# A change to a kernel

A Trainium2 kernel in raw Bass. Each change is traced through the code before it is run; then its result is given, and at the end why.

## The inputs

From the reference program:

~~~python
kernel_name = 'mk_flamingo_gated_d1_seqx_r4_e62d9c'
~~~

The reference program's inputs, by name, type and shape:

~~~text
x: float32 [32, 128, 256]
ctx_1024: float32 [32, 128, 256]
g_xattn: float32 [1]
g_ffn: float32 [1]
L0_xattn_Wt: float32 [128, 128]
L0_xattn_Wp: float32 [128, 128]
L0_xattn_Wg: float32 [128, 128]
L0_xattn_Wz: float32 [8, 16, 16]
L0_xattn_gamma: float32 [128]
L0_xattn_beta: float32 [128]
L0_ffn_Wq: float32 [512, 256]
L0_ffn_keys: float32 [4, 128, 2, 64]
L0_ffn_down_embed: float32 [4096, 256]
L0_ffn_up_embed: float32 [4096, 256]
L0_ffn_Wg: float32 [1024, 256]
L0_ffn_Wu: float32 [1024, 256]
L0_ffn_Wd: float32 [256, 1024]
~~~

## The kernel

This version passes the check below. Parts that the changes do not touch are left out, as marked.

~~~python
from collections import namedtuple
from contextlib import ExitStack
import concourse.bass as bass
from concourse import mybir
F32 = mybir.dt.float32
BF16 = mybir.dt.bfloat16
I32 = mybir.dt.int32
U16 = mybir.dt.uint16
ALU = mybir.AluOpType
ACT = mybir.ActivationFunctionType
AX_X = mybir.AxisListType.X
P = 128
TOPK = 8
# ... lines 14 to 23 stand in the diff
def hold(eng, sem):
    eng.sem_inc(sem, 1)
class Chain:
    def __init__(self, eng, sem, held):
        self.eng, self.sem, self.held = eng, sem, held
        self.n, self.beside = 0, None
    def did(self, instruction):
        instruction.then_inc(self.sem, 1)
        self.n += 1
    def settle(self):
        if self.beside:
            self.beside()
        need(self.eng, self.sem, self.n)
# ... lines 37 to 39 left out
def gated_block(nc, x, ctx, attn_w, cols, wq, keys_t, table, last_row, wg_t, wu_t, wd_t,
                consts, iota8, CG, out):
    B, _, D = x.shape
    HEADS = keys_t.shape[1] // 2
    NH2 = 2 * HEADS
    KN = wq.shape[0]
    NKEYS = keys_t.shape[2]
# ... lines 47 to 79 stand in the diff
        def bank(name):
            return stack.enter_context(nc.psum_tensor(name, [P, 512], F32))
        def sem(name):
            return stack.enter_context(nc.semaphore(name))
        attn_sb = sb("attn_sb", [P, 4, P])
        wzt_sb = sb("wzt_sb", [P, P])
        cols_sb = sb("cols_sb", [P, 4])
        gains = sb("gains", [P, 2])
        gain_gamma = sb("gain_gamma", [P, 1])
        gain_beta = sb("gain_beta", [P, 1])
        wk_sb = sb("wk_sb", [P, KT, NH2 * NKEYS])
        wg_sb = sb("wg_sb", [P, KT, INTER])
        wu_sb = sb("wu_sb", [P, KT, INTER])
        wd_sb = sb("wd_sb", [P, PARTS, D])
        consts_sb = sb("consts_sb", [P, 2, P])
        iota_sb = sb("iota_sb", [P, TOPK], U16)
        ident = consts_sb[:, 0, :]
        group_mean = consts_sb[:, 1, :]
        wp_attn, wg_attn, wt_attn, wz_attn = (attn_sb[:, k, :] for k in range(4))
        last_sb = sb("last_sb", [P, 2 * D])
# ... lines 100 to 117 stand in the diff
        sc = sb("sc", [P, 32])
        top = sb("top", [P, NH2, TOPK])
        top_ix = sb("top_ix", [P, NH2, TOPK], U16)
        pair_sum = sb("pair_sum", [P, HEADS, TOPK, TOPK])
        best = sb("best", [P, HEADS, TOPK])
        best_ix = sb("best_ix", [P, SLOTS], U16)
# ... lines 124 to 127 left out
        picked = sb("picked", [P, NH2 * TOPK, TOPK], BF16)
        key_no = sb("key_no", [P, NH2 * TOPK])
        prob = sb("prob", [P, SLOTS])
        clamped = sb("clamped", [P, SLOTS])
        exp_sum = sb("exp_sum", [P, HEADS])
        exp_inv = sb("exp_inv", [P, HEADS])
# ... lines 134 to 150 stand in the diff
        cols_loaded = sem("cols_loaded")
        keys_loaded = sem("keys_loaded")
# ... lines 153 to 159 stand in the diff
        wzt_ready = sem("wzt_ready")
        wk_ps_ready = sem("wk_ps_ready")
        wk_ready = sem("wk_ready")
        attn_steps = sem("attn_steps")
        ffn_steps = sem("ffn_steps")
        dve_held = sem("dve_held")
        pool_held = sem("pool_held")
# ... lines 167 to 173 stand in the diff
        xc_used = sem("xc_used")
        affine_ready = sem("affine_ready")
# ... lines 176 to 183 stand in the diff
        gathered = [sem(f"gathered{g}") for g in range(RING)]
        dots_ready = sem("dots_ready")
        silu_ready = sem("silu_ready")
        w_ready = sem("w_ready")
# ... lines 188 to 207 stand in the diff
                need(sp, xc_used, i - 1)
                sp.dma_start(x_sb[:, i % 2, :], x[i, :, :]).then_inc(x_loaded[i % 2], 16)
# ... lines 210 to 216 stand in the diff
            sp.dma_start(wq_sb, wq).then_inc(keys_loaded, 16)
            load(1)
            sp.dma_start(wg_sb[:, :, :], wg_t).then_inc(mlp_loaded, 16)
# ... lines 220 to 234 stand in the diff
                pool.memset(rows[:, GS * g:GS * (g + 1), :], 0.0).then_inc(rows_cleared, 1)
            pool.wait_ge(rows_cleared, RING)
            for c in range(B):
                pool.wait_ge(idx_ready, c + 1)
                for g in range(GROUPS):
                    n = GROUPS * c + g
                    need(pool, rows_used, n - RING + 1)
                    hold(pool, pool_held)
                    for j in range(GS):
                        pool.indirect_dma_start(
                            rows[:, GS * (n % RING) + j, :], None, table,
                            bass.IndirectOffsetOnAxis(ap=idx[:, c % 2, GS * g + j:GS * g + j + 1], axis=0),
                            bounds_check=LAST - 1, oob_is_err=False).then_inc(gathered[n % RING], 16)
        @block.vector
        def _(dve):
            attn_chain = Chain(dve, attn_steps, dve_held)
            ffn_chain = Chain(dve, ffn_steps, dve_held)
# ... lines 252 to 260 left out
            def normed(chain, src, k):
                mean, half_var = mv[:, k, 0:1], sc[:, 8 * k:8 * k + 1]
                rstd = sc[:, 8 * k + 1:8 * k + 2]
# ... lines 264 to 272 left out
            sum_g, mean_g = sc[:, 16:17], sc[:, 17:18]
            dm, q_var, half_att2, half_var_x, rs_x = (sc[:, k:k + 1] for k in range(18, 23))
            scale_x, shift_x = sc[:, 23:24], sc[:, 24:25]
            def norm_x(i):
                dve.wait_ge(x_loaded[i % 2], 32 * (i // 2 + 1))
                mean, rstd = normed(attn_chain, x_sb[:, i % 2, :], 0)
# ... lines 279 to 298 stand in the diff
                dve.scalar_tensor_tensor(out=q_var, in0=dm, scalar=dm, in1=var_c, op0=ALU.mult,
                                         op1=ALU.add).then_inc(q_ready, 1)
                k = (ATT_SCALE * CG) ** 2 / 2
                attn_chain.did(dve.tensor_scalar(half_att2, sum_g, sum_g, k, ALU.mult, ALU.mult))
# ... lines 303 to 309 stand in the diff
                dve.wait_ge(affine_ready, i + 1)
                attn_chain.did(dve.scalar_tensor_tensor(out=shift_x, in0=scale_x, scalar=mean_g, in1=gain_beta[:, :],
                                                        op0=ALU.mult, op1=ALU.subtract))
            def residual(i):
# ... lines 314 to 342 stand in the diff
                    top[:, 0:HEADS, :].unsqueeze(3).broadcast_to([P, HEADS, TOPK, TOPK]),
                    top[:, HEADS:NH2, :].unsqueeze(2).broadcast_to([P, HEADS, TOPK, TOPK]), ALU.add))
                ffn_chain.settle_apart()
                sums = pair_sum[:, :, :, :].rearrange("p h a b -> p h (a b)")
                for hd in range(HEADS):
                    made = dve.max(best[:, hd, :], sums[:, hd, :])
                ffn_chain.did(made)
                ffn_chain.settle_apart()
                for hd in range(HEADS):
                    made = dve.max_index(best_ix[:, TOPK * hd:TOPK * (hd + 1)], best[:, hd, :], sums[:, hd, :])
                ffn_chain.did(made)
                dve.tensor_tensor(shifted[:, :, :], best[:, :, :], best[:, :, 0:1].broadcast_to([P, HEADS, TOPK]),
                                  ALU.subtract).then_inc(shift_ready, 1)
            def decode(i):
                ffn_chain.settle()
                ffn_chain.did(dve.tensor_scalar(rank[:, 0:SLOTS], best_ix[:, :], 3, None, ALU.logical_shift_right))
                ffn_chain.did(dve.tensor_scalar(rank[:, SLOTS:2 * SLOTS], best_ix[:, :], TOPK - 1, None, ALU.bitwise_and))
                ffn_chain.settle()
                ffn_chain.did(dve.tensor_tensor(onehot[:, :, :],
                                            rank[:, :].unsqueeze(2).broadcast_to([P, NH2 * TOPK, TOPK]),
# ... lines 363 to 369 stand in the diff
                                            ALU.mult))
                ffn_chain.settle()
                ffn_chain.did(dve.tensor_reduce(key_no[:, :], picked[:, :, :], AX_X, ALU.add))
                ffn_chain.settle()
                dve.scalar_tensor_tensor(out=idx[:, i % 2, :], in0=key_no[:, 0:SLOTS], scalar=float(NKEYS),
                                         in1=key_no[:, SLOTS:2 * SLOTS], op0=ALU.mult, op1=ALU.add).then_inc(idx_ready, 1)
            def shares(i):
# ... lines 377 to 391 left out
                ffn_chain.settle()
            def dot(c, s):
                n = GROUPS * c + s // GS
                if s % GS == 0:
                    need(dve, dots_ready, n)
# ... lines 397 to 404 stand in the diff
                c, g = divmod(n, GROUPS)
# ... lines 406 to 521 stand in the diff
            def silu_dots(n):
# ... lines 523 to 529 stand in the diff
                need(act, rows_used, n + 1 - DIAGS)
                for j in range(0 if g == 0 else 1, GS + 1):
                    made = act.activation(diag[:, n % DIAGS, j - 1, :] if j else diag_last[:, :], ident, ACT.Copy,
                                          scale=w[:, c % 2, GS * g + j:GS * g + j + 1])
# ... lines 534 to 645 stand in the diff
                    place = NH2 * kt + ph
                    made = pe.matmul(wk_banks[place // 4][:, NKEYS * (place % 4):NKEYS * (place % 4 + 1)],
# ... lines 648 to 688 stand in the diff
    from concourse import mybir as _mybir
    from concourse.bass_utils import run_bass_kernel_spmd
    a = {k: np.asarray(v) for k, v in inputs.items()}
# ... lines 692 to 695 left out
    kt = d // c
# ... lines 697 to 730 left out
~~~

## The check

Each version is built for the chip and then run in the instruction-level simulator with its race detector on. The run must end, and the outputs must be finite and agree with the reference within bounds. A version can fail by a data race, a semaphore race, a deadlock, NaN or inf, wrong values, a read of memory that it has not written, or a refusal by the build. The simulator fills memory that was never written with NaN and refuses most reads of bytes that still belong to an earlier tile.

## Change 1, to the kernel above

~~~diff
--- before.py
+++ after.py
@@ -14,10 +14,14 @@
 EPS = 1e-5
 ATT_SCALE = 0.125
 MINUS_GUESS = float(0x5F3759DF - (1 << 22) - (1 << 31))
-BATCH = 4
-NORM_X, PRODUCTS, SUMS, MEANS, VAR, AFFINE, RESIDUAL = range(1, 8)
-NORM_H, TURN, SIMS, TOPS, PAIRS, DECODE, SHARES = 0, 0, 1, 2, 3, 4, 5
-ADD_EXPERTS = 2
+PAIR = 2
+NORM_X, GZ, PRODUCT, COPY_GZ, SUMS, MEANS, SPREAD, VAR, AFFINE, SCALE_Z, RESIDUAL = (
+    -28, -28, -26, -26, -24, -23, -21, -21, -19, -18, -17)
+NORM_H, TURN, COPY_HT, SIMS, TOPS, PAIRS, EXPS, DECODE, SHARES = -15, -14, -12, (-11, -10), (-9, -8), -6, -5, -5, -2
+SILU, WEIGH, DIAG, MERGE = 1, 1, 2, 3
+UP, UP_SILU, GATE = (-1, 4, 7, 12), 2, 2
+DOWN, FINISH = (16, 20), (18, 22)
+FOLD = -22
 def need(eng, sem, value):
     if value > 0:
         eng.wait_ge(sem, value)
@@ -47,33 +51,44 @@
     INTER = wg_t.shape[2]
     KT = D // P
     PARTS = INTER // P
+    FILLS = len(UP)
     SLOTS = HEADS * TOPK
     GS = 4
     GROUPS = SLOTS // GS
     EXPERTS = table.shape[0]
     LAST = EXPERTS - 1
-    RING = 8
-    DIAGS = 3
-    X1S = 12
-    BATCHES = B // BATCH
-    assert GROUPS == PARTS == 8 and B % BATCH == 0
-    up_at, down_at = {}, {}
-    for b in range(BATCHES):
-        begin = GROUPS * (BATCH * b + 2) + 2
-        for q in range(PARTS):
-            up_at[begin + (4 * q if b + 1 < BATCHES else 3 * q // 2)] = b, q
-        for t in range(BATCH):
-            down_at[GROUPS * (BATCH * b + 6) + 1 + 2 * t if b + 1 < BATCHES else GROUPS * B - 2 + t] = BATCH * b + t
-    assert len(up_at) == BATCHES * PARTS and len(down_at) == B
+    RING = 12
+    DIAGS = 4
+    X1S = 6
+    HS = 3
+    SUMS_AT_ONCE = 2
+    PAIRS_OF = B // PAIR
+    assert GROUPS == PARTS == 8 and B % PAIR == 0 and FILLS * PAIR == PARTS
+    BEGIN, END = NORM_X, GROUPS * B + FINISH[1] + 1
+    def tile_at(t, place):
+        i, rest = divmod(t - place, GROUPS)
+        return i if rest == 0 and 0 <= i < B else None
+    def part_at(t, later):
+        for q in range(FILLS):
+            b, rest = divmod(t - UP[q] - later, GROUPS * PAIR)
+            if rest == 0 and 0 <= b < PAIRS_OF:
+                return b, q
+        return None
+    def end_at(t, places):
+        for k in range(PAIR):
+            b, rest = divmod(t - places[k], GROUPS * PAIR)
+            if rest == 0 and 0 <= b < PAIRS_OF:
+                return PAIR * b + k
+        return None
+    def group_at(t, later):
+        return t - later if 0 <= t - later < GROUPS * B else None
     a_fill = {}
-    for seg in range(GROUPS * B):
-        if seg == 0:
-            a_fill["turn", 0] = len(a_fill)
-        if seg % GROUPS == TURN and seg // GROUPS + 1 < B:
-            a_fill["turn", seg // GROUPS + 1] = len(a_fill)
-        if seg in up_at:
-            a_fill["gate", up_at[seg]] = len(a_fill)
-    assert len(a_fill) == B + BATCHES * PARTS
+    for t in range(BEGIN, END):
+        if part_at(t, 0) is not None:
+            a_fill["gate", part_at(t, 0)] = len(a_fill)
+        if tile_at(t, TURN) is not None:
+            a_fill["turn", tile_at(t, TURN)] = len(a_fill)
+    assert len(a_fill) == B + FILLS * PAIRS_OF
     with ExitStack() as stack:
         def sb(name, shape, dt=F32):
             return stack.enter_context(nc.sbuf_tensor(name, shape, dt))
@@ -100,18 +115,19 @@
         x_sb = sb("x_sb", [P, 2, D])
         ctx_sb = sb("ctx_sb", [P, 2, D])
         x1 = sb("x1", [P, X1S, D])
-        h = sb("h", [P, 2, D])
-        ht = sb("ht", [P, 2, KT, BATCH * P])
+        h = sb("h", [P, HS, D])
+        ht = sb("ht", [P, 2, KT, PAIR * P])
         idx = sb("idx", [P, 2, SLOTS], I32)
         pv = sb("pv", [P, 2, SLOTS + 1])
-        dots = sb("dots", [P, 2, SLOTS + 1])
+        dots = sb("dots", [P, HS, SLOTS + 1])
         silu = sb("silu", [P, 2, SLOTS + 1])
         w = sb("w", [P, 2, SLOTS + 1])
         xn = sb("xn", [P, D])
-        g_copy = sb("g_copy", [P, D])
-        y_sb = sb("y_sb", [P, D])
+        gz_copy = sb("gz_copy", [P, 2, 2 * D])
+        y_sb = sb("y_sb", [P, 2, D])
         att_out = sb("att_out", [P, D])
-        products = sb("products", [P, GS, D])
+        products = sb("products", [P, GS, D], BF16)
+        last_product = sb("last_product", [P, D], BF16)
         bn = sb("bn", [P, 3, 6])
         mv = sb("mv", [P, 2, 2])
         rowstats = sb("rowstats", [P, 3])
@@ -134,17 +150,16 @@
         rows = sb("rows", [P, RING * GS, 2 * D])
         diag = sb("diag", [P, DIAGS, GS, P])
         diag_last = sb("diag_last", [P, P])
-        mlp_m = sb("mlp_m", [P, 2 * PARTS, BATCH * P])
-        wq_sb = mlp_m[0:KN, 0:NH2 * D // (BATCH * P), :].rearrange("p a b -> p (a b)").rearrange("p (a b) -> p a b", b=D)
-        keys_sb = mlp_m[0:KN, PARTS:PARTS + NH2 * NKEYS // (BATCH * P), :].rearrange("p a b -> p (a b)").rearrange(
+        mlp_m = sb("mlp_m", [P, 2, PARTS, PAIR * P])
+        wq_sb = mlp_m[0:KN, 0, :, :].rearrange("p a b -> p (a b)").rearrange("p (a b) -> p a b", b=D)
+        keys_sb = mlp_m[0:KN, 1, 0:NH2 * NKEYS // (PAIR * P), :].rearrange("p a b -> p (a b)").rearrange(
             "p (a b) -> p a b", b=NKEYS)
         ps_p = bank("ps_p")
         ps_gz = bank("ps_gz")
         ps_sim = [bank("ps_sim0"), bank("ps_sim1")]
         ps_a = bank("ps_a")
         ps_u = bank("ps_u")
-        ps_g = bank("ps_g")
-        ps_m = bank("ps_m")
+        ps_sum = [bank("ps_sum0"), bank("ps_sum1")]
         STAT = D
         x_loaded = [sem("x_loaded0"), sem("x_loaded1")]
         attn_loaded = sem("attn_loaded")
@@ -153,7 +168,7 @@
         last_loaded = sem("last_loaded")
         mlp_loaded = sem("mlp_loaded")
         consts_loaded = sem("consts_loaded")
-        stored = [sem("stored0"), sem("stored1")]
+        stored = [sem(f"stored{k}") for k in range(X1S)]
         gains_ready = sem("gains_ready")
         setup_dve = sem("setup_dve")
         wzt_ps_ready = sem("wzt_ps_ready")
@@ -167,7 +182,7 @@
         xn_ready = sem("xn_ready")
         gz_ready = sem("gz_ready")
         p_ready = sem("p_ready")
-        g_copied = sem("g_copied")
+        gz_copied = sem("gz_copied")
         stats_ready = sem("stats_ready")
         avg_ready = sem("avg_ready")
         q_ready = sem("q_ready")
@@ -176,8 +191,8 @@
         att_ready = sem("att_ready")
         x1_ready = sem("x1_ready")
         h_ready = sem("h_ready")
-        s_ready = sem("s_ready")
-        s_taken = sem("s_taken")
+        s_ready = [sem("s_ready0"), sem("s_ready1")]
+        s_taken = [sem("s_taken0"), sem("s_taken1")]
         idx_ready = sem("idx_ready")
         shift_ready = sem("shift_ready")
         exp_ready = sem("exp_ready")
@@ -188,20 +203,21 @@
         diag_ready = sem("diag_ready")
         rows_cleared = sem("rows_cleared")
         rows_used = sem("rows_used")
-        experts_added = sem("experts_added")
         a_ready = sem("a_ready")
         a_taken = sem("a_taken")
         u_ready = sem("u_ready")
         u_taken = sem("u_taken")
-        m_ready = sem("m_ready")
+        down_ready = sem("down_ready")
         finished = sem("finished")
         block = stack.enter_context(nc.Block())
         def x1_of(i):
             return x1[:, i % X1S, :]
-        def ht_of(i):
-            return ht[:, i // BATCH % 2, :, P * (i % BATCH):P * (i % BATCH + 1)]
+        def sum_of(i):
+            return ps_sum[i % SUMS_AT_ONCE][:, 0:D]
+        def stat_of(a, b):
+            return ps_p[:, STAT + a:STAT + b]
         def mlp_part(b, q):
-            return mlp_m[:, PARTS * (b % 2) + q, :]
+            return mlp_m[:, b % 2, 2 * q:2 * q + 2, :].rearrange("p a b -> p (a b)")
         @block.sync
         def _(sp):
             def load(i):
@@ -210,7 +226,7 @@
                 sp.dma_start(ctx_sb[:, i % 2, :], ctx[i, :, :]).then_inc(x_loaded[i % 2], 16)
             def store(i):
                 sp.wait_ge(finished, i + 1)
-                sp.dma_start(out[i, :, :], x1_of(i)).then_inc(stored[i % 2], 16)
+                sp.dma_start(out[i, :, :], x1_of(i)).then_inc(stored[i % X1S], 16)
             load(0)
             sp.dma_start(attn_sb[:, :, :], attn_w).then_inc(attn_loaded, 16)
             sp.dma_start(keys_sb, keys_t).then_inc(keys_loaded, 16)
@@ -220,15 +236,15 @@
             sp.dma_start(wu_sb[:, :, :], wu_t).then_inc(mlp_loaded, 16)
             sp.dma_start(wd_sb[:, :, :], wd_t).then_inc(mlp_loaded, 16)
             sp.dma_start(last_sb[:, :], last_row).then_inc(last_loaded, 16)
-            load(2)
-            load(3)
-            for seg in range(GROUPS * (B + 1)):
-                if seg % GROUPS == SUMS and seg // GROUPS + 4 < B:
-                    load(seg // GROUPS + 4)
-                if seg - 1 in down_at:
-                    store(down_at[seg - 1])
-            for k in range(2):
-                sp.wait_ge(stored[k], 16 * (B // 2))
+            for t in range(BEGIN, END + 2):
+                i = tile_at(t, SUMS)
+                if i is not None and i + 2 < B:
+                    load(i + 2)
+                i = end_at(t, FINISH)
+                if i is not None:
+                    store(i)
+            for k in range(X1S):
+                sp.wait_ge(stored[k], 16 * len(range(k, B, X1S)))
         @block.gpsimd
         def _(pool):
             for g in range(RING):
@@ -279,20 +295,22 @@
                 need(dve, p_ready, i)
                 dve.tensor_scalar(xn[:, :], x_sb[:, i % 2, :], mean, rstd, ALU.subtract, ALU.mult).then_inc(xn_ready, 1)
             def z_stats(i):
-                dve.wait_ge(g_copied, i + 1)
-                attn_chain.did(dve.bn_stats(bn[:, 2, :], ps_gz[:, D:2 * D]))
-                need(dve, x1_ready, i)
-                dve.scalar_tensor_tensor(out=y_sb[:, :], in0=ctx_sb[:, i % 2, :], scalar=gains[:, 0:1],
+                dve.wait_ge(gz_copied, i + 1)
+                attn_chain.did(dve.bn_stats(bn[:, 2, :], gz_copy[:, i % 2, D:2 * D]))
+                need(dve, x1_ready, i - 1)
+                dve.scalar_tensor_tensor(out=y_sb[:, i % 2, :], in0=ctx_sb[:, i % 2, :], scalar=gains[:, 0:1],
                                          in1=x_sb[:, i % 2, :], op0=ALU.mult, op1=ALU.add).then_inc(xc_used, 1)
                 attn_chain.settle_apart()
+                need(dve, avg_ready, 2 * i - 1)
                 dve.bn_aggr(rowstats[:, 1:3], bn[:, 2, :]).then_inc(stats_ready, 1)
             def pg_sums(i):
                 dve.wait_ge(p_ready, i + 1)
-                dve.tensor_tensor_reduce(g_copy[:, :], ps_p[:, 0:D], g_copy[:, :], 1.0, 0.0, ALU.mult, ALU.add,
+                g = gz_copy[:, i % 2, 0:D]
+                dve.tensor_tensor_reduce(g, ps_p[:, 0:D], g, 1.0, 0.0, ALU.mult, ALU.add,
                                          rowstats[:, 0:1]).then_inc(stats_ready, 1)
             def spread_stats(i):
                 dve.wait_ge(avg_ready, 2 * i + 1)
-                attn_chain.did(dve.tensor_copy(sc[:, 16:18], ps_p[:, STAT:STAT + 2]))
+                attn_chain.did(dve.tensor_copy(sc[:, 16:18], stat_of(0, 2)))
                 attn_chain.settle()
                 attn_chain.did(dve.tensor_scalar(dm, mean_c, mean_g, None, ALU.subtract))
                 attn_chain.settle()
@@ -303,7 +321,7 @@
             def affine(i):
                 dve.wait_ge(avg_ready, 2 * i + 2)
                 attn_chain.settle()
-                attn_chain.did(dve.tensor_scalar(half_var_x, ps_p[:, STAT + 2:STAT + 3], half_att2, EPS / 2, ALU.mult, ALU.add))
+                attn_chain.did(dve.tensor_scalar(half_var_x, stat_of(2, 3), half_att2, EPS / 2, ALU.mult, ALU.add))
                 attn_chain.settle()
                 rsqrt(attn_chain, half_var_x, rs_x, sc[:, 25:26])
                 dve.tensor_scalar(scale_x, rs_x, sum_g, gain_gamma[:, :], ALU.mult, ALU.mult).then_inc(affine_ready, 1)
@@ -314,29 +332,29 @@
                 dve.wait_ge(att_ready, i + 1)
                 dve.wait_ge(xc_used, i + 1)
                 if i >= X1S:
-                    dve.wait_ge(stored[i % 2], 16 * ((i - X1S) // 2 + 1))
+                    dve.wait_ge(stored[i % X1S], 16 * (i // X1S))
                 attn_chain.settle()
-                dve.scalar_tensor_tensor(out=x1_of(i), in0=y_sb[:, :], scalar=shift_x,
+                dve.scalar_tensor_tensor(out=x1_of(i), in0=y_sb[:, i % 2, :], scalar=shift_x,
                                          in1=att_out[:, :], op0=ALU.subtract, op1=ALU.add).then_inc(x1_ready, 1)
             def norm_h(i):
                 dve.wait_ge(x1_ready, i + 1)
                 mean, rstd = normed(ffn_chain, x1_of(i), 1)
-                dve.tensor_scalar(h[:, i % 2, :], x1_of(i), mean, rstd, ALU.subtract, ALU.mult).then_inc(h_ready, 1)
+                dve.tensor_scalar(h[:, i % HS, :], x1_of(i), mean, rstd, ALU.subtract, ALU.mult).then_inc(h_ready, 1)
                 dve.wait_ge(h_ready, i + 1)
-                ffn_chain.did(dve.tensor_tensor_reduce(products[:, 0, :], h[:, i % 2, :], last_sb[:, 0:D], 1.0, 0.0, ALU.mult,
-                                                       ALU.add, dots[:, i % 2, 0:1]))
+                ffn_chain.did(dve.tensor_tensor_reduce(last_product[:, :], h[:, i % HS, :], last_sb[:, 0:D], 1.0, 0.0, ALU.mult,
+                                                       ALU.add, dots[:, i % HS, 0:1]))
             def sim(ph):
                 return ps_sim[ph // HEADS][:, NKEYS * (ph % HEADS):NKEYS * (ph % HEADS + 1)]
-            def key_tops(i):
-                dve.wait_ge(s_ready, i + 1)
+            def key_tops(i, f):
+                dve.wait_ge(s_ready[f], i + 1)
                 hold(dve, dve_held)
-                for ph in range(NH2):
+                for ph in range(HEADS * f, HEADS * (f + 1)):
                     made = dve.max(top[:, ph, :], sim(ph))
                 ffn_chain.did(made)
                 ffn_chain.settle_apart()
-                for ph in range(NH2):
+                for ph in range(HEADS * f, HEADS * (f + 1)):
                     made = dve.max_index(top_ix[:, ph, :], top[:, ph, :], sim(ph))
-                made.then_inc(s_taken, 1)
+                made.then_inc(s_taken[f], 1)
             def pair_tops(i):
                 ffn_chain.did(dve.tensor_tensor(
                     pair_sum[:, :, :, :],
@@ -363,7 +381,8 @@
                                             iota_sb[:, :].unsqueeze(1).broadcast_to([P, NH2 * TOPK, TOPK]),
                                             ALU.is_equal))
                 ffn_chain.settle()
-                dve.wait_ge(s_taken, i + 1)
+                dve.wait_ge(s_taken[0], i + 1)
+                dve.wait_ge(s_taken[1], i + 1)
                 ffn_chain.did(dve.tensor_tensor(picked[:, :, :].rearrange("p (f k) a -> p f k a", k=TOPK),
                                             onehot[:, :, :].rearrange("p (f k) a -> p f k a", k=TOPK),
                                             top_ix[:, :, :].unsqueeze(2).broadcast_to([P, NH2, TOPK, TOPK]),
@@ -397,8 +416,8 @@
                     if s == 0:
                         dve.wait_ge(ffn_steps, ffn_chain.n)
                     dve.wait_ge(gathered[n % RING], 16 * GS * (n // RING + 1))
-                made = dve.tensor_tensor_reduce(products[:, s % GS, :], h[:, c % 2, :], rows[:, GS * (n % RING) + s % GS, 0:D],
-                                                1.0, 0.0, ALU.mult, ALU.add, dots[:, c % 2, 1 + s:2 + s])
+                made = dve.tensor_tensor_reduce(products[:, s % GS, :], h[:, c % HS, :], rows[:, GS * (n % RING) + s % GS, 0:D],
+                                                1.0, 0.0, ALU.mult, ALU.add, dots[:, c % HS, 1 + s:2 + s])
                 if s % GS == GS - 1:
                     made.then_inc(dots_ready, 1)
             def weigh(n):
@@ -406,116 +425,103 @@
                 a, b = (0 if g == 0 else 1 + GS * g), 1 + GS * (g + 1)
                 dve.wait_ge(silu_ready, n + 1)
                 dve.tensor_tensor(w[:, c % 2, a:b], silu[:, c % 2, a:b], pv[:, c % 2, a:b], ALU.mult).then_inc(w_ready, 1)
-            def add_experts(i):
-                dve.wait_ge(rows_used, GROUPS * (i + 1))
-                dve.scalar_tensor_tensor(out=x1_of(i), in0=ps_g[:, 0:D], scalar=gains[:, 1:2], in1=x1_of(i),
-                                         op0=ALU.mult, op1=ALU.add).then_inc(experts_added, 1)
             def gate(b, q):
-                dve.wait_ge(u_ready, PARTS * b + q + 1)
+                dve.wait_ge(u_ready, FILLS * b + q + 1)
                 dve.wait_ge(a_taken, a_fill["gate", (b, q)] + 1)
                 dve.tensor_tensor(mlp_part(b, q), mlp_part(b, q), ps_u[:, :], ALU.mult).then_inc(u_taken, 1)
-            def add_mlp(i):
-                dve.wait_ge(m_ready, i + 1)
-                dve.wait_ge(experts_added, i + 1)
-                dve.scalar_tensor_tensor(out=x1_of(i), in0=ps_m[:, 0:D], scalar=gains[:, 1:2], in1=x1_of(i),
+            def finish(i):
+                dve.wait_ge(rows_used, GROUPS * (i + 1))
+                dve.wait_ge(down_ready, i + 1)
+                dve.scalar_tensor_tensor(out=x1_of(i), in0=sum_of(i), scalar=gains[:, 1:2], in1=x1_of(i),
                                          op0=ALU.mult, op1=ALU.add).then_inc(finished, 1)
-            norm_x(0)
+            class Dots:
+                def __init__(self, n):
+                    self.n, self.s = n, GS if n is None else 0
+                def one(self):
+                    if self.s < GS:
+                        c, g = divmod(self.n, GROUPS)
+                        dot(c, GS * g + self.s)
+                        self.s += 1
+                def rest(self):
+                    while self.s < GS:
+                        self.one()
+                def beside(self, chain, part, *of):
+                    chain.beside = self.one
+                    part(*of)
+                    chain.beside = None
             dve.wait_ge(gains_ready, 1)
             dve.wait_ge(cols_loaded, 16)
             dve.tensor_scalar(gain_gamma[:, :], cols_sb[:, 0:1], gains[:, 0:1], ATT_SCALE * CG, ALU.mult,
                               ALU.mult).then_inc(setup_dve, 1)
             dve.tensor_scalar(gain_beta[:, :], cols_sb[:, 1:2], gains[:, 0:1], None, ALU.mult).then_inc(setup_dve, 1)
             dve.wait_ge(setup_dve, 2)
-            z_stats(0)
-            pg_sums(0)
-            spread_stats(0)
-            affine(0)
-            dve.wait_ge(last_loaded, 16)
-            residual(0)
-            norm_h(0)
-            key_tops(0)
-            pair_tops(0)
-            dve.wait_ge(consts_loaded, 32)
-            decode(0)
-            shares(0)
-            norm_x(1)
-            z_stats(1)
-            pg_sums(1)
-            spread_stats(1)
-            affine(1)
-            residual(1)
-            class Dots:
-                def __init__(self, c):
-                    self.c, self.s = c, 0
-                def until(self, end):
-                    while self.c < B and self.s < end:
-                        dot(self.c, self.s)
-                        n = GROUPS * self.c + self.s // GS - 1
-                        if self.s % GS == 0 and n >= 0:
-                            weigh(n)
-                        self.s += 1
-                def beside(self, chain, part, i, end):
-                    chain.beside = lambda: self.until(min(self.s + 1, end))
-                    part(i)
-                    chain.beside = None
-            def window(win):
-                n, m = win + 1, win + 2
-                dots_c = Dots(win)
-                for seg in range(GROUPS):
-                    end = GS * (seg + 1)
-                    at = GROUPS * win + seg
-                    if seg == RESIDUAL and m < B:
-                        residual(m)
-                    if seg == NORM_H and n < B:
-                        norm_h(n)
-                    if seg == ADD_EXPERTS and win > 0:
-                        add_experts(win - 1)
-                    if seg == TOPS and n < B:
-                        key_tops(n)
-                    if seg == PAIRS and n < B:
-                        dots_c.beside(ffn_chain, pair_tops, n, end)
-                    if seg == DECODE and n < B:
-                        dots_c.beside(ffn_chain, decode, n, end)
-                    if seg == SHARES and n < B:
-                        dots_c.beside(ffn_chain, shares, n, end)
-                    if seg == NORM_X and m < B:
-                        dots_c.beside(attn_chain, norm_x, m, end)
-                    if seg == SUMS and m < B:
-                        z_stats(m)
-                        pg_sums(m)
-                    if seg == MEANS and m < B:
-                        dots_c.until(end - 2)
-                        spread_stats(m)
-                    if seg == AFFINE and m < B:
-                        dots_c.beside(attn_chain, affine, m, end)
-                    if at - 1 in up_at:
-                        dots_c.until(end - 2)
-                        gate(*up_at[at - 1])
-                    if win == B and seg == 0:
-                        weigh(GROUPS * B - 1)
-                    if at - 1 in down_at:
-                        dots_c.until(end - 1)
-                        add_mlp(down_at[at - 1])
-                    dots_c.until(end)
-            for win in range(B + 1):
-                window(win)
+            for t in range(BEGIN, END):
+                of_group = Dots(group_at(t, 0))
+                i = tile_at(t, SPREAD)
+                if i is not None:
+                    of_group.beside(attn_chain, spread_stats, i)
+                i = tile_at(t, RESIDUAL)
+                if i is not None:
+                    residual(i)
+                i = tile_at(t, NORM_H)
+                if i is not None:
+                    if i == 0:
+                        dve.wait_ge(last_loaded, 16)
+                    of_group.beside(ffn_chain, norm_h, i)
+                i = end_at(t, FINISH)
+                if i is not None:
+                    finish(i)
+                for f in range(2):
+                    i = tile_at(t, TOPS[f])
+                    if i is not None:
+                        key_tops(i, f)
+                i = tile_at(t, PAIRS)
+                if i is not None:
+                    of_group.beside(ffn_chain, pair_tops, i)
+                i = tile_at(t, DECODE)
+                if i is not None:
+                    if i == 0:
+                        dve.wait_ge(consts_loaded, 32)
+                    of_group.beside(ffn_chain, decode, i)
+                i = tile_at(t, SHARES)
+                if i is not None:
+                    of_group.beside(ffn_chain, shares, i)
+                i = tile_at(t, NORM_X)
+                if i is not None:
+                    of_group.beside(attn_chain, norm_x, i)
+                i = tile_at(t, SUMS)
+                if i is not None:
+                    z_stats(i)
+                    pg_sums(i)
+                i = tile_at(t, AFFINE)
+                if i is not None:
+                    of_group.beside(attn_chain, affine, i)
+                of_group.rest()
+                part = part_at(t, GATE)
+                if part is not None:
+                    gate(*part)
+                n = group_at(t, WEIGH)
+                if n is not None:
+                    weigh(n)
         @block.scalar
         def _(act):
             act.dma_start(cols_sb[:, :], cols).then_inc(cols_loaded, 16)
             act.dma_start(consts_sb[:, :, :], consts).then_inc(consts_loaded, 16)
             act.dma_start(iota_sb[:, :], iota8).then_inc(consts_loaded, 16)
-            def copy_g(i):
+            def copy_gz(i):
                 act.wait_ge(gz_ready, i + 1)
-                need(act, stats_ready, 2 * i)
-                act.activation(g_copy[:, :], ps_gz[:, 0:D], ACT.Copy).then_inc(g_copied, 1)
+                need(act, stats_ready, 2 * i - 2)
+                need(act, att_ready, i - 1)
+                act.activation(gz_copy[:, i % 2, :], ps_gz[:, :], ACT.Copy).then_inc(gz_copied, 1)
             def scale_z(i):
                 act.wait_ge(affine_ready, i + 1)
                 need(act, x1_ready, i)
-                act.activation(att_out[:, :], ps_gz[:, D:2 * D], ACT.Copy, scale=sc[:, 23:24]).then_inc(att_ready, 1)
+                act.activation(att_out[:, :], gz_copy[:, i % 2, D:2 * D], ACT.Copy, scale=sc[:, 23:24]).then_inc(att_ready, 1)
             def copy_ht(i):
                 act.wait_ge(a_ready, a_fill["turn", i] + 1)
-                need(act, u_ready, PARTS * (i // BATCH - 1))
-                act.activation(ht_of(i), ps_a[:, 0:D].rearrange("p (k t) -> p k t", k=KT), ACT.Copy).then_inc(a_taken, 1)
+                need(act, u_ready, FILLS * (i // PAIR - 1))
+                act.activation(ht[:, i // PAIR % 2, :, P * (i % PAIR):P * (i % PAIR + 1)],
+                               ps_a[:, 0:D].rearrange("p (k t) -> p k t", k=KT), ACT.Copy).then_inc(a_taken, 1)
             def exps(i):
                 act.wait_ge(shift_ready, i + 1)
                 act.activation(expo[:, :, :], shifted[:, :, :], ACT.Exp).then_inc(exp_ready, 1)
@@ -523,7 +529,7 @@
                 c, g = divmod(n, GROUPS)
                 a, b = (0 if g == 0 else 1 + GS * g), 1 + GS * (g + 1)
                 act.wait_ge(dots_ready, n + 1)
-                act.activation(silu[:, c % 2, a:b], dots[:, c % 2, a:b], ACT.Silu).then_inc(silu_ready, 1)
+                act.activation(silu[:, c % 2, a:b], dots[:, c % HS, a:b], ACT.Silu).then_inc(silu_ready, 1)
             def diags(n):
                 c, g = divmod(n, GROUPS)
                 act.wait_ge(w_ready, n + 1)
@@ -534,112 +540,104 @@
                 made.then_inc(diag_ready, 1)
             def silu_gate(b, q):
                 act.wait_ge(a_ready, a_fill["gate", (b, q)] + 1)
-                need(act, m_ready, BATCH * (b - 1))
+                need(act, down_ready, PAIR * (b - 1))
                 act.activation(mlp_part(b, q), ps_a[:, :], ACT.Silu).then_inc(a_taken, 1)
-            act.wait_ge(cols_loaded, 16)
-            act.activation(gains[:, :], cols_sb[:, 2:4], ACT.Tanh).then_inc(gains_ready, 1)
-            act.wait_ge(wzt_ps_ready, 1)
-            act.activation(wzt_sb[:, :], ps_g[:, 0:P], ACT.Copy).then_inc(wzt_ready, 1)
-            copy_g(0)
             wk_flat = wk_sb[:, :, :].rearrange("p k n -> p (k n)")
             def copy_wk(q, src):
                 act.wait_ge(wk_ps_ready, q + 1)
                 act.activation(wk_flat[:, 512 * q:512 * (q + 1)], src[:, :], ACT.Copy).then_inc(wk_ready, 1)
-            copy_wk(0, ps_sim[0])
-            scale_z(0)
-            copy_wk(1, ps_sim[1])
-            copy_wk(2, ps_a)
-            copy_wk(3, ps_u)
-            copy_ht(0)
-            exps(0)
+            act.wait_ge(cols_loaded, 16)
+            act.activation(gains[:, :], cols_sb[:, 2:4], ACT.Tanh).then_inc(gains_ready, 1)
+            act.wait_ge(wzt_ps_ready, 1)
+            act.activation(wzt_sb[:, :], ps_sum[0][:, 0:P], ACT.Copy).then_inc(wzt_ready, 1)
             act.wait_ge(consts_loaded, 32)
-            copy_g(1)
-            scale_z(1)
-            for at in range(GROUPS * B + GROUPS):
-                win, seg = divmod(at, GROUPS)
-                n, m = win + 1, win + 2
-                if at - 1 in up_at:
-                    silu_gate(*up_at[at - 1])
-                if seg == DECODE and n < B:
-                    exps(n)
-                if seg == TURN and n < B:
-                    copy_ht(n)
-                if seg == PRODUCTS and m < B:
-                    copy_g(m)
-                if at < GROUPS * B:
-                    silu_dots(at)
-                if 0 < at <= GROUPS * B:
-                    diags(at - 1)
-                if seg == AFFINE and m < B:
-                    scale_z(m)
+            for t in range(BEGIN, END):
+                n = group_at(t, DIAG)
+                if n is not None:
+                    diags(n)
+                part = part_at(t, UP_SILU)
+                if part is not None:
+                    silu_gate(*part)
+                n = group_at(t, SILU)
+                if n is not None:
+                    silu_dots(n)
+                i = tile_at(t, EXPS)
+                if i is not None:
+                    exps(i)
+                i = tile_at(t, SCALE_Z)
+                if i is not None:
+                    scale_z(i)
+                i = tile_at(t, COPY_GZ)
+                if i is not None:
+                    copy_gz(i)
+                i = tile_at(t, COPY_HT)
+                if i is not None:
+                    copy_ht(i)
+                if t == FOLD + 2:
+                    for q, src in enumerate((ps_sim[0], ps_sim[1], ps_a, ps_u)):
+                        copy_wk(q, src)
         @block.tensor
         def _(pe):
             def attn_gz(i):
                 pe.wait_ge(x_loaded[i % 2], 32 * (i // 2 + 1))
-                need(pe, att_ready, i)
+                need(pe, gz_copied, i)
                 pe.matmul(ps_gz[:, 0:D], wg_attn, ctx_sb[:, i % 2, :], start=True, stop=True)
                 pe.matmul(ps_gz[:, D:2 * D], wzt_sb[:, :], ctx_sb[:, i % 2, :], start=True,
                           stop=True).then_inc(gz_ready, 1)
             def attn_p(i):
                 pe.wait_ge(xn_ready, i + 1)
+                need(pe, affine_ready, i)
                 pe.matmul(ps_p[:, 0:D], wp_attn, xn[:, :], start=True, stop=True).then_inc(p_ready, 1)
             def group_means(i):
                 pe.wait_ge(stats_ready, 2 * i + 2)
-                pe.matmul(ps_p[:, STAT:STAT + 2], group_mean, rowstats[:, 0:2], start=True,
-                          stop=True).then_inc(avg_ready, 1)
+                pe.matmul(stat_of(0, 2), group_mean, rowstats[:, 0:2], start=True, stop=True).then_inc(avg_ready, 1)
             def group_var(i):
                 pe.wait_ge(q_ready, i + 1)
-                pe.matmul(ps_p[:, STAT + 2:STAT + 3], group_mean, sc[:, 19:20], start=True,
-                          stop=True).then_inc(avg_ready, 1)
+                pe.matmul(stat_of(2, 3), group_mean, sc[:, 19:20], start=True, stop=True).then_inc(avg_ready, 1)
             def turn_h(i):
                 pe.wait_ge(h_ready, i + 1)
                 need(pe, a_taken, a_fill["turn", i])
                 for kt in range(KT):
-                    made = pe.transpose(ps_a[:, P * kt:P * (kt + 1)], h[:, i % 2, P * kt:P * (kt + 1)], ident)
+                    made = pe.transpose(ps_a[:, P * kt:P * (kt + 1)], h[:, i % HS, P * kt:P * (kt + 1)], ident)
                 made.then_inc(a_ready, 1)
-            def sims(i):
+            def sims(i, f):
                 pe.wait_ge(a_taken, a_fill["turn", i] + 1)
-                need(pe, s_taken, i)
-                for f in range(2):
-                    for kt in range(KT):
-                        made = pe.matmul(ps_sim[f][:, :], ht_of(i)[:, kt, :], wk_sb[:, kt, 512 * f:512 * (f + 1)],
-                                         start=(kt == 0), stop=(kt == KT - 1))
-                made.then_inc(s_ready, 1)
+                need(pe, s_taken[f], i)
+                at = P * (i % PAIR)
+                for kt in range(KT):
+                    made = pe.matmul(ps_sim[f][:, :], ht[:, i // PAIR % 2, kt, at:at + P], wk_sb[:, kt, 512 * f:512 * (f + 1)],
+                                     start=(kt == 0), stop=(kt == KT - 1))
+                made.then_inc(s_ready[f], 1)
             def mlp_up(b, q):
-                need(pe, a_taken, a_fill["gate", (b, q)])
-                for kt in range(KT):
-                    made = pe.matmul(ps_a[:, :], wg_sb[:, kt, P * q:P * (q + 1)], ht[:, b % 2, kt, :],
-                                     start=(kt == 0), stop=(kt == KT - 1))
-                made.then_inc(a_ready, 1)
-                need(pe, u_taken, PARTS * b + q)
-                for kt in range(KT):
-                    made = pe.matmul(ps_u[:, :], wu_sb[:, kt, P * q:P * (q + 1)], ht[:, b % 2, kt, :],
-                                     start=(kt == 0), stop=(kt == KT - 1))
-                made.then_inc(u_ready, 1)
+                pe.wait_ge(a_taken, a_fill["turn", PAIR * b + PAIR - 1] + 1)
+                for of, ready, taken, before, weights_ in (
+                        (ps_a, a_ready, a_taken, a_fill["gate", (b, q)], wg_sb),
+                        (ps_u, u_ready, u_taken, FILLS * b + q, wu_sb)):
+                    need(pe, taken, before)
+                    for k in range(2):
+                        part = 2 * q + k
+                        for kt in range(KT):
+                            made = pe.matmul(of[:, PAIR * P * k:PAIR * P * (k + 1)], weights_[:, kt, P * part:P * (part + 1)],
+                                             ht[:, b % 2, kt, :], start=(kt == 0), stop=(kt == KT - 1))
+                    made.then_inc(ready, 1)
             def mlp_down(i):
-                b, t = divmod(i, BATCH)
-                pe.wait_ge(u_taken, PARTS * (b + 1))
-                need(pe, finished, i)
-                for q in range(PARTS):
-                    made = pe.matmul(ps_m[:, 0:D], mlp_part(b, q)[:, P * t:P * (t + 1)], wd_sb[:, q, :],
-                                     start=(q == 0), stop=(q == PARTS - 1))
-                made.then_inc(m_ready, 1)
+                b, k = divmod(i, PAIR)
+                pe.wait_ge(u_taken, FILLS * (b + 1))
+                for part in range(PARTS):
+                    made = pe.matmul(sum_of(i), mlp_m[:, b % 2, part, P * k:P * (k + 1)], wd_sb[:, part, :],
+                                     start=False, stop=(part == PARTS - 1))
+                made.then_inc(down_ready, 1)
             def experts(n):
                 c, g = divmod(n, GROUPS)
                 pe.wait_ge(diag_ready, n + 1)
                 if g == 0:
-                    need(pe, experts_added, c)
+                    need(pe, finished, c - SUMS_AT_ONCE + 1)
                 for j in range(0 if g == 0 else 1, GS + 1):
                     s = GS * g + j
                     up = last_sb[:, D:2 * D] if s == 0 else rows[:, GS * (n % RING) + j - 1, D:2 * D]
-                    made = pe.matmul(ps_g[:, 0:D], diag[:, n % DIAGS, j - 1, :] if j else diag_last[:, :], up,
-                                     start=(s == 0), stop=(s == SLOTS))
+                    made = pe.matmul(sum_of(c), diag[:, n % DIAGS, j - 1, :] if j else diag_last[:, :], up,
+                                     start=(s == 0), stop=False)
                 made.then_inc(rows_used, 1)
-            pe.wait_ge(attn_loaded, 16)
-            pe.matmul(ps_g[:, 0:P], wt_attn, wz_attn, start=True, stop=True).then_inc(wzt_ps_ready, 1)
-            pe.wait_ge(wzt_ready, 1)
-            attn_gz(0)
-            attn_p(0)
             wk_banks = (ps_sim[0], ps_sim[1], ps_a, ps_u)
             def fold_keys(kt):
                 for ph in range(NH2):
@@ -648,41 +646,48 @@
                                      wq_sb[:, ph, P * kt:P * (kt + 1)], keys_sb[:, ph, :], start=True, stop=True)
                     if place % 4 == 3:
                         made.then_inc(wk_ps_ready, 1)
-            pe.wait_ge(consts_loaded, 32)
-            group_means(0)
-            group_var(0)
-            pe.wait_ge(keys_loaded, 32)
-            fold_keys(0)
-            pe.wait_ge(affine_ready, 1)
-            fold_keys(1)
-            pe.wait_ge(wk_ready, 4)
-            turn_h(0)
-            sims(0)
-            attn_gz(1)
-            attn_p(1)
-            group_means(1)
-            group_var(1)
-            pe.wait_ge(mlp_loaded, 48)
-            for at in range(GROUPS * B + GROUPS):
-                win, seg = divmod(at, GROUPS)
-                n, m = win + 1, win + 2
-                if seg == SIMS and n < B:
-                    sims(n)
-                if 2 <= at < GROUPS * B + 2:
-                    experts(at - 2)
-                if seg == TURN and n < B:
-                    turn_h(n)
-                if seg == PRODUCTS and m < B:
-                    attn_gz(m)
-                    attn_p(m)
-                if seg == MEANS and m < B:
-                    group_means(m)
-                if seg == VAR and m < B:
-                    group_var(m)
-                if at in up_at:
-                    mlp_up(*up_at[at])
-                if at in down_at:
-                    mlp_down(down_at[at])
+            pe.wait_ge(attn_loaded, 16)
+            pe.matmul(ps_sum[0][:, 0:P], wt_attn, wz_attn, start=True, stop=True).then_inc(wzt_ps_ready, 1)
+            pe.wait_ge(wzt_ready, 1)
+            for t in range(BEGIN, END):
+                for f in range(2):
+                    i = tile_at(t, SIMS[f])
+                    if i is not None:
+                        if i == 0 and f == 0:
+                            pe.wait_ge(wk_ready, 4)
+                        sims(i, f)
+                n = group_at(t, MERGE)
+                if n is not None:
+                    experts(n)
+                i = tile_at(t, GZ)
+                if i is not None:
+                    attn_gz(i)
+                i = end_at(t, DOWN)
+                if i is not None:
+                    mlp_down(i)
+                part = part_at(t, 0)
+                if part is not None:
+                    if part == (0, 0):
+                        pe.wait_ge(mlp_loaded, 48)
+                    mlp_up(*part)
+                i = tile_at(t, TURN)
+                if i is not None:
+                    turn_h(i)
+                i = tile_at(t, PRODUCT)
+                if i is not None:
+                    attn_p(i)
+                i = tile_at(t, MEANS)
+                if i is not None:
+                    if i == 0:
+                        pe.wait_ge(consts_loaded, 32)
+                    group_means(i)
+                i = tile_at(t, VAR)
+                if i is not None:
+                    group_var(i)
+                if t == FOLD:
+                    pe.wait_ge(keys_loaded, 32)
+                    for kt in range(KT):
+                        fold_keys(kt)
 def kernel(**inputs):
     import numpy as np
     import concourse.bacc as bacc
~~~

### Trace

1. The diff, in order.
- Constants: slot times of a software pipeline; BATCH 4 becomes PAIR 2.
- Sizes: RING 12, DIAGS 4, X1S 6, HS 3; the `a_fill` order of ps_a is rebuilt from t.
- SBUF: h, dots, ht, gz_copy, y_sb resized; products and last_product in BF16; mlp_m `[P,2,8,256]` with wq_sb/keys_sb aliased onto it.
- PSUM: ps_g and ps_m become ps_sum[0..1].
- Semaphores: stored x6, gz_copied, s_ready/s_taken per half, down_ready; experts_added is gone.
- SP, DVE, ACT and PE bodies become loops over t.

2. Shapes. GROUPS=8 gives SLOTS=32, HEADS=4, NH2=8. Banks of 512 with `2*D` columns and the KT=2 layout fit D=256, INTER=1024, NKEYS=128. The wq_sb view has 8·256=2048 floats, and `mlp_m[0:KN,0,:,:]` has 8·256. keys_sb needs 1024, which is 4·256. Banks: p, gz, sim x2, a, u, sum x2 = 8. SBUF: rows 98304 B, the large weights 32768, mlp_m 16384, diag with diag_last 8704, all the rest about 40 KiB; near 191 KiB against about 208 usable. Space holds.

3. ps_a ordering. Fills by t mod 16: turn 2 and 10; gate 4, 7, 12, 15. ACT takes them at 4 and 12 (`copy_ht`) and 6, 9, 14, 1 (`silu_gate`), the same order, so the a_taken counts mean what a_fill says. Does PE at t=12 deadlock on ACT's copy_ht at t=12? That ACT slot first runs diags(10), which needs w_ready 11 (weigh(10), DVE t=11) and rows_used 7, then silu_dots(11), which needs dots from DVE t=11. DVE t=11 needs avg_ready from PE t=9. Nothing there needs PE t=12. The same holds at t=4.

4. ps_a at start-up. The `wk_ready` wait moved to sims(0,0) at t=-11, while turn_h(0) overwrites ps_a at t=-14 with `need(pe, a_taken, 0)` empty. Can it overtake copy_wk(2, ps_a)? turn_h(0) waits `h_ready` 1, from norm_h(0), from x1_ready 1, from residual(0), from `att_ready` 1, from scale_z(0) at ACT t=-18. The four copy_wk stand at ACT t=-20, before it. The Trainium skill's PSUM page states that ScalarE's queue is strict FIFO, so att_ready covers them. ps_sim and ps_u are written after the wk_ready wait. The first mlp_m overwrite, silu_gate(0,0), follows mlp_up and so the folds.

5. ps_sum. experts(8c) at PE t=8c+3 has start=True and waits finished c-1, so tile c-2 is drained. The last experts is at 8c+10. mlp_down comes at 8c+16 for even c, 8c+12 for odd c, with start=False after all experts of that tile. Is the bit still set? The PSUM page says start (first_mm) clears only its own bank and quadrants. The other live tile is in the other bank, and tile c+2 starts only after finish(c). The merged sum times gains[:,1:2] equals the two former adds.
- finish(even) is at DVE 8c+18 after PE 8c+16; finish(odd) at 8c+14 after 8c+12. Tile 2's experts at PE t=19 need finished 1, given at DVE t=18.
- `finish` waits rows_used 8(i+1) and down_ready i+1, so no write of that bank is in flight.

6. MLP. mlp_up(b,0) at 16b-1 waits for the turn of tile 2b+1, copied at 16b-4. Its two 256-column groups in a bank run one after the other, so the second start clears bits of a finished group. Gates at 16b+1, 6, 9, 14 precede each next fill and the down at 16b+16. silu_gate(b) waits down_ready 2(b-1), covering the b-2 readers. copy_ht waits u_ready 4(b-1), covering ht's readers; sims precede those ups on PE.

7. Attention bank ps_p. attn_p(i) at 8i-26 waits affine_ready i, and affine(i-1) ran at 8i-27. group_means(i) waits stats_ready 2i+2, so pg_sums has read P. spread_stats copies before q_ready, and group_var waits q_ready. DVE and PE therefore never share this bank at once. rowstats: `need(dve, avg_ready, 2*i-1)` is exactly means(i-1). norm_x(i+1) at 8i-20 falls between spread(i) at 8i-21 and affine(i) at 8i-19. It uses sc from 0 and mv slot 0, while affine uses sc 16..25; parts of `normed` are left out.

8. gz_copy: copy_gz(i) waits stats_ready 2i-2, the pg_sums of i-2, and att_ready i-1, the scale_z of i-2. attn_gz(i) waits gz_copied i. y_sb: `need(dve, x1_ready, i-1)` covers residual(i-2). scale_z waits x1_ready i for att_out. sc[:,23:24] is rewritten at 8i-19 after residual(i-1) waited att_ready i at 8i-25. These counts agree.

9. h and dots. norm_h(i) at 8i-15 runs beside dots of tile i-2; modulo 3 the slots differ. Slot i-3's dots ended at 8i-17, and weigh of its last group, at 8i-16, waited for ACT's silu. Tile i's h is last read at 8i+7 and rewritten at 8i+9. PE's transpose of i-3 is implied by the earlier key_tops waits.

10. Gather. Pool's `n - RING + 1` gives 1 at n=12: experts(0) done, and that implies its dot through w and diag. DVE waits 64·(n//12+1) on that slot's semaphore, with a round's four DMAs all counted. idx slot i%2 is rewritten at 8i-5 after tile i-2's last gather was waited for at 8i-9. diags(n) waits rows_used n-3, freeing slot n-4, and diag_last at n=8c likewise.

11. Stores and loads. residual(6) waits stored[0] ≥ 16, from store(0). residual(i) at 8i-17 follows finish(i-6) at 8i-30 at the latest. load(i+2) waits xc_used i+1, from z_stats(i), which waited gz_copied i+1, so PE has read ctx. Final waits count `len(range(k,B,6))` stores each. DVE's last loop t is 8B+22; the last finish is 8B+6.

12. Key halves. sims(i,0) at 8i-11 waits a_taken from ACT 8i-12 and s_taken[0] ≥ i; key_tops(i,0) reads bank sim0 at 8i-9 while PE may write sim1, another bank. decode waits both s_taken. Exps at 8i-5 follow pair_tops at 8i-6, and shares at 8i-2 follow.

13. Start-up loads: PE waits consts_loaded at MEANS(0), before ident in turn_h. DVE waits last_loaded before norm_h(0), and this reaches PE through diag_ready. gains_ready precedes DVE's loop; PE waits mlp_loaded at (0,0).

14. BF16 products: is precision lost? The used result is the accumulator in `dots`, which is F32; the elementwise output is scratch that nothing reads. The Trainium skill gives VectorE FP32 internal compute. Even rounded products would shift a 256-term dot slightly.

15. Weighing. No wait cycle, unguarded reuse or miscounted semaphore was found. The riskiest new access is turn_h(0) writing ps_a without wk_ready, closed by the h_ready to att_ready path behind the in-order ACT copies. Left over are the unprinted lines of `normed` and `settle_apart`, and the builder's view of BF16 output in the reduce. The forecast is a pass.

Verdict before the run: it passes the check (chance of passing: 84 in 100).

### Result

The version passed the check. It also gave the right result on a Trainium2 chip.

## Why change 1 passed

A near version failed with a data race:

~~~text
PsumBankConflict: PSUM bank conflict (core 0): PE WRITE(ps_turn) and the earlier DVE READ(ps_turn) both use PSUM bank 6, partitions 0-31, and nothing orders them: the earlier instruction is DVE instruction #63 and engine PE is only synchronized with DVE instructions through #60.
Prior Instruction I-3968 : DVE TensorCopy wait:S[avg_ready]>=3 out=[dt.float32@sc_set+16:[[32, 128], [1, 2]]] in=[dt.float32@ps_turn_set+256:[[512, 128], [1, 2]]]  update:S[attn_steps]++1
[cut]
~~~

From that version to this one (the hunks that bear on the fault; 14 others are left out):

~~~diff
--- before.py
+++ after.py
@@ -17,10 +17,10 @@
 PAIR = 2
 NORM_X, GZ, PRODUCT, COPY_GZ, SUMS, MEANS, SPREAD, VAR, AFFINE, SCALE_Z, RESIDUAL = (
-    -28, -28, -27, -26, -25, -24, -22, -21, -19, -18, -16)
+    -28, -28, -26, -26, -24, -23, -21, -21, -19, -18, -17)
 NORM_H, TURN, COPY_HT, SIMS, TOPS, PAIRS, EXPS, DECODE, SHARES = -15, -14, -12, (-11, -10), (-9, -8), -6, -5, -5, -2
-SILU, WEIGH, DIAG, EXPERTS = 1, 1, 2, 3
-UP, UP_SILU, GATE = (-1, 3, 7, 11), 2, 3
-DOWN, FINISH = (17, 20), (19, 22)
-FOLD = -23
+SILU, WEIGH, DIAG, MERGE = 1, 1, 2, 3
+UP, UP_SILU, GATE = (-1, 4, 7, 12), 2, 2
+DOWN, FINISH = (16, 20), (18, 22)
+FOLD = -22
 def need(eng, sem, value):
     if value > 0:
@@ -83,4 +83,11 @@
     def group_at(t, later):
         return t - later if 0 <= t - later < GROUPS * B else None
+    a_fill = {}
+    for t in range(BEGIN, END):
+        if part_at(t, 0) is not None:
+            a_fill["gate", part_at(t, 0)] = len(a_fill)
+        if tile_at(t, TURN) is not None:
+            a_fill["turn", tile_at(t, TURN)] = len(a_fill)
+    assert len(a_fill) == B + FILLS * PAIRS_OF
     with ExitStack() as stack:
         def sb(name, shape, dt=F32):
@@ -153,7 +160,5 @@
         ps_a = bank("ps_a")
         ps_u = bank("ps_u")
-        ps_turn = bank("ps_turn")
-        ps_sum = bank("ps_sum")
-        sum_homes = [ps_sum[:, 0:D], ps_sum[:, D:2 * D], ps_p[:, D:2 * D]]
+        ps_sum = [bank("ps_sum0"), bank("ps_sum1")]
         STAT = D
         x_loaded = [sem("x_loaded0"), sem("x_loaded1")]
@@ -199,6 +204,4 @@
         rows_cleared = sem("rows_cleared")
         rows_used = sem("rows_used")
-        turn_ready = sem("turn_ready")
-        turn_taken = sem("turn_taken")
         a_ready = sem("a_ready")
         a_taken = sem("a_taken")
@@ -211,7 +214,7 @@
             return x1[:, i % X1S, :]
         def sum_of(i):
-            return sum_homes[i % SUMS_AT_ONCE]
+            return ps_sum[i % SUMS_AT_ONCE][:, 0:D]
         def stat_of(a, b):
-            return ps_turn[:, STAT + a:STAT + b]
+            return ps_p[:, STAT + a:STAT + b]
         def mlp_part(b, q):
             return mlp_m[:, b % 2, 2 * q:2 * q + 2, :].rearrange("p a b -> p (a b)")
@@ -516,8 +519,8 @@
                 act.activation(att_out[:, :], gz_copy[:, i % 2, D:2 * D], ACT.Copy, scale=sc[:, 23:24]).then_inc(att_ready, 1)
             def copy_ht(i):
-                act.wait_ge(turn_ready, i + 1)
+                act.wait_ge(a_ready, a_fill["turn", i] + 1)
                 need(act, u_ready, FILLS * (i // PAIR - 1))
                 act.activation(ht[:, i // PAIR % 2, :, P * (i % PAIR):P * (i % PAIR + 1)],
-                               ps_turn[:, 0:D].rearrange("p (k t) -> p k t", k=KT), ACT.Copy).then_inc(turn_taken, 1)
+                               ps_a[:, 0:D].rearrange("p (k t) -> p k t", k=KT), ACT.Copy).then_inc(a_taken, 1)
             def exps(i):
                 act.wait_ge(shift_ready, i + 1)
@@ -584,22 +587,20 @@
             def attn_p(i):
                 pe.wait_ge(xn_ready, i + 1)
-                need(pe, stats_ready, 2 * i)
+                need(pe, affine_ready, i)
                 pe.matmul(ps_p[:, 0:D], wp_attn, xn[:, :], start=True, stop=True).then_inc(p_ready, 1)
             def group_means(i):
                 pe.wait_ge(stats_ready, 2 * i + 2)
-                need(pe, q_ready, i)
                 pe.matmul(stat_of(0, 2), group_mean, rowstats[:, 0:2], start=True, stop=True).then_inc(avg_ready, 1)
             def group_var(i):
                 pe.wait_ge(q_ready, i + 1)
-                need(pe, affine_ready, i)
                 pe.matmul(stat_of(2, 3), group_mean, sc[:, 19:20], start=True, stop=True).then_inc(avg_ready, 1)
             def turn_h(i):
                 pe.wait_ge(h_ready, i + 1)
-                need(pe, turn_taken, i)
+                need(pe, a_taken, a_fill["turn", i])
                 for kt in range(KT):
-                    made = pe.transpose(ps_turn[:, P * kt:P * (kt + 1)], h[:, i % HS, P * kt:P * (kt + 1)], ident)
-                made.then_inc(turn_ready, 1)
+                    made = pe.transpose(ps_a[:, P * kt:P * (kt + 1)], h[:, i % HS, P * kt:P * (kt + 1)], ident)
+                made.then_inc(a_ready, 1)
             def sims(i, f):
-                pe.wait_ge(turn_taken, i + 1)
+                pe.wait_ge(a_taken, a_fill["turn", i] + 1)
                 need(pe, s_taken[f], i)
                 at = P * (i % PAIR)
~~~

The easiest place to break was the bank that holds the group statistics. PE writes that bank and DVE reads it, partly in columns that do not overlap. The PSUM page decides the case: two engines on one bank and 32-partition quadrant at once collide, whichever columns they touch.

Here `stat_of` returns `ps_p[:, STAT + a:STAT + b]`, and each PE writer of ps_p waits for earlier DVE reads:
- `need(pe, affine_ready, i)` before attn_p(i), for the statistics reads of tile i-1;
- `stats_ready` at 2i+2 before group_means(i), for pg_sums(i);
- `q_ready` at i+1 before group_var(i), for the copy in spread_stats(i).

The transposes now fill ps_a, where `a_taken` against `a_fill` orders them with the gate fills.

The near version put the statistics in ps_turn beside the transposes. Its message names a DVE copy of two columns at +256 waiting `avg_ready` >= 3, which is spread_stats(1). The PE write is likely turn_h(0): it waits only `h_ready` 1, since `need(pe, turn_taken, i)` is empty at i=0. turn_h(1) needs a later `h_ready`. SPREAD -22 puts spread_stats(1) at t=-14, also the time of turn_h(0), and no wait links them.

The trace in hindsight. The forecast was right. Step 7 decided it: it matched the PE writers of ps_p with the earlier DVE reads. Steps 3 and 4 closed the other half, the transposes in ps_a. Recounted: the fills and takes of ps_a, the ps_sum times (experts of tile 2 at t=19 after finish(0) at t=18), `stats_ready` 2i-2, and the SBUF parts 98304, 32768, 16384 and 8704 bytes. Step 7 left parts of `normed` unseen, and step 15 left `settle_apart` and the builder's view of BF16 output in the reduce open. The pass settles these for this build and these inputs, and the chip run gave the right result too.

To carry over. When a change puts a second kind of data into a PSUM bank, list each engine's accesses to the whole bank, whatever the columns, and find for each PE write the wait that covers the last DVE or ACT read, including first trips where a `need` with value 0 emits nothing.
